# A change to a kernel

A Trainium2 kernel in Tile. Each change is traced through the code before it is run; then its result is given, and at the end why.

## The inputs

The reference program's inputs, by name, type and shape:

~~~text
x: float32 [12500, 128]
src: int32 [212500]
dst: int32 [212500]
edge_attr_16: float32 [212500, 16]
edge_attr_9: float32 [212500, 9]
edge_weight: float32 [212500]
edge_weight1: float32 [212500, 1]
L0_gnn_W: float32 [128, 128]
L0_gnn_W_e: float32 [4, 16]
L0_gnn_a: float32 [4, 64]
L0_gnn_ln_scale: float32 [128]
L0_gnn_ln_bias: float32 [128]
L1_gnn_W: float32 [128, 128]
L1_gnn_b: float32 [128]
L2_gnn_weights: float32 [5, 32, 32]
L3_gnn_W_l: float32 [128, 128]
L3_gnn_b_l: float32 [128]
L3_gnn_W_r: float32 [128, 128]
L3_gnn_gamma: float32 [128]
L3_gnn_beta: float32 [128]
~~~

## The kernel

This version passes the check below. Parts that the changes do not touch are left out, as marked.

~~~python
import math
from contextlib import ExitStack
import numpy as np
import concourse.bass as bass
import concourse.tile as tile
from concourse import bass_isa, mybir
from concourse.bass import ds
from concourse.masks import make_identity
from concourse._compat import with_exitstack
F = mybir.dt.float32
I = mybir.dt.int32
B16 = mybir.dt.bfloat16
AF = mybir.ActivationFunctionType
ALU = mybir.AluOpType
AX = mybir.AxisListType
DVE = mybir.EngineType.DVE
SP = mybir.EngineType.SP
PSUM = bass.MemoryType.PSUM
DRAM = bass.MemoryType.DRAM
NOSYNC = mybir.DependencyInfo(mybir.DependencyClass.NoSync, mybir.DependencyReason.DATA)
P = 128
T = 8
GE = P * T
W = 128
H = 4
# ... lines 26 to 29 left out
K = SG * T
SH = 64
HALO = 40
L = K + 2 * HALO
PADF = SH + HALO + 24
LAG = 7
NBK = 4
UN = 20
SL = 32
# ... lines 39 to 68 left out
def _real_cg(l1, l2, l3):
# ... lines 70 to 72 left out
    return [[[float(v) if abs(v) > 1e-9 else 0.0 for v in r] for r in m] for m in C]
@with_exitstack
def gnn_kernel(ctx: ExitStack, tc, x, src, dst, ef16, ef9, ew, W0, We0, a0, lns, lnb, W1, b1,
               W2, Wl, bl, Wr, gam, bet, out):
    nc = tc.nc
    N, D = x.shape
    E = src.shape[0]
    assert D == P
    NF, tail = divmod(E, GE)
    NG = NF + (tail > 0)
    NB = -(-N // P)
    LR = N - (NB - 1) * P
    AW = -(-max(NB * P, N + 1 + W) // 4) * 4
    W0_ = NB * 64 // 98 // NBK * NBK
    NW = NB - W0_
    G0 = E * W0_ * P // (N * GE) + 2
    GM = 8
    NS = (NB + XB + 1) * SL
# ... lines 91 to 96 stand in the diff
    dram = ctx.enter_context(tc.tile_pool(name="dram", bufs=1, space=DRAM))
    ctx.enter_context(nc.allow_non_contiguous_dma(reason="small parameters, once"))
    def load_edges(t, v, g0, g1, fill, k):
        full = min(g1, NF)
        if full > g0:
            nc.sync.dma_start(
                t[:, : full - g0, :],
                v[g0 * GE * k : full * GE * k].rearrange("(g p t) -> p g t", p=P, t=T * k))
        if g1 > NF:
            j, e0 = NF - g0, NF * GE
            rp, rem = divmod(tail, T)
            pool.memset(t[:, j, :], fill)
            if rp:
                nc.sync.dma_start(t[:rp, j, :], v[e0 * k : (e0 + rp * T) * k].rearrange("(p t) -> p t", t=T * k))
            if rem:
                nc.sync.dma_start(t[rp : rp + 1, j, : rem * k], v[None, (e0 + rp * T) * k : E * k])
    def rows(b0, nb):
        full = min(nb, NB - 1 - b0) if LR < P else nb
# ... lines 115 to 140 left out
    cps = ctx.enter_context(tc.tile_pool(name="cps", bufs=1, space=PSUM))
    iop = cps.tile([P, W], F, name="iop")
    vec.tensor_copy(iop, io)
    eps = cst.tile([P, 1], F, name="eps")
    pool.memset(eps, EPS)
    ones = cst.tile([P, P], F, name="ones")
    pool.memset(ones, 1.0)
    ident16 = cst.tile([P, P], B16, name="ident16")
    vec.tensor_copy(ident16, ident)
    wnode = cst.tile([P, NW], F, name="wnode")
    pool.iota(wnode, pattern=[[P, NW]], base=W0_ * P, channel_multiplier=0, allow_small_or_imprecise_dtypes=True)
    hexp = cst.tile([P, H, HD], F, name="hexp")
    pool.iota(hexp, pattern=[[1, H], [0, HD]], base=0, channel_multiplier=0, allow_small_or_imprecise_dtypes=True)
    vec.tensor_scalar(hexp, hexp, pcol, None, op0=ALU.is_equal)
    hexp = hexp.rearrange("p h d -> p (h d)")
    def bcast(v, name):
        t = cst.tile([P, D], F, name=name)
        nc.sync.dma_start(t, v[None, :].to_broadcast([P, D]))
# ... lines 159 to 169 stand in the diff
    NSG = NG // SG
    NK = -(-NB // NBK)
    done = [min(NG - 1, E * min(NBK * P * (k + 1), N) // (N * GE) + 2) for k in range(NK)]
    assert NG % SG == 0
    dpad = dram.tile([TOT], I, name="dpad")
    rel16 = dram.tile([NG * T, P], B16, name="rel16")
    with tc.tile_pool(name="ed", bufs=1) as ep:
        di = ep.tile([P, NG, T], I, name="di")
        load_edges(di, dst, 0, NG, N, 1)
        load_edges(si, src, 0, NG, 0, 1)
        df = ep.tile([P, NG, T], F, name="df")
        vec.tensor_copy(df, di)
        ends = ep.tile([1, max(PADF, TOT - PADF - E)], I, name="ends")
        vec.memset(ends, -1)
        nc.sync.dma_start(dpad[None, :PADF], ends[:, :PADF])
        ends2 = ep.tile([1, TOT - PADF - E], I, name="ends2")
# ... lines 186 to 199 left out
        vec.tensor_scalar(bad[1], seq[0], float(N), None, op0=ALU.is_lt)
# ... lines 201 to 203 left out
        vec.tensor_reduce(ext[:, 0, NG:], bad[0], AX.X, ALU.max)
        red = ep.tile([P, 2, NG + 1], F, name="red")
        pool.partition_all_reduce(red, ext, P, bass_isa.ReduceOp.max)
        base = ep.tile([P, NG], F, name="base")
        vec.tensor_scalar_mul(base, red[:, 1, :NG], -1.0)
        vec.tensor_copy(bi, base)
        vec.tensor_tensor(rel, df, base[:, :, None].to_broadcast([P, NG, T]), ALU.subtract)
        vec.tensor_scalar(widx, base, pcol, None, op0=ALU.add)
        span = ep.tile([P, NG], F, name="span")
        vec.tensor_tensor(span, red[:, 0, :NG], base, ALU.subtract)
# ... lines 214 to 220 stand in the diff
        vec.scalar_tensor_tensor(worst, red[:, 0, NG:], float(W), most, op0=ALU.mult, op1=ALU.max)
        least = ep.tile([P, NG], F, name="least")
        vec.memset(least, 0.0)
        for k, g in enumerate(done):
            if g + 1 < NG:
                vec.memset(least[:, g + 1 :], float(min(NBK * P * (k + 1), N)))
        vec.memset(least[:, G0:], float(W0_ * P))
        for k, g in enumerate(done):
            if g + 1 >= G0 and g + 1 < NG:
                vec.memset(least[:, g + 1 :], float(min(NBK * P * (k + 1), N)))
        vec.tensor_tensor(least, base, least, ALU.is_lt)
        UP = NG * T // P
        edge = ep.tile([P, 2, NW], F, name="edge")
        vec.tensor_copy(edge[:, 0, :], wnode)
        vec.tensor_scalar(edge[:, 1, :], wnode, float(P), float(N), op0=ALU.add, op1=ALU.min)
        below = ep.tile([P, 2, NW, UP], F, name="below")
        for k, at in enumerate((P - 1, 0)):
            unit = seq[0].rearrange("p (u e) -> p u e", e=P)[:, :, at]
            vec.tensor_tensor(below[:, k], unit[:, None, :].to_broadcast([P, NW, UP]),
                              edge[:, k, :, None].to_broadcast([P, NW, UP]), ALU.is_lt)
        units = ep.tile([P, 2, NW], F, name="units")
        vec.tensor_reduce(units, below, AX.X, ALU.add)
        with tc.tile_pool(name="bgp", bufs=1, space=PSUM) as pp:
            pun = pp.tile([P, 2, NW], F, name="pun")
            pe.matmul(pun.rearrange("p k w -> p (k w)"), ones, units.rearrange("p k w -> p (k w)"),
                      start=True, stop=True)
            vec.tensor_scalar(begin, pun[:, 0, :], float(P), float(E - UN * P), op0=ALU.mult, op1=ALU.min)
            vec.tensor_copy(units[:, 1, :], pun[:, 1, :])
            vec.tensor_tensor(units[:, 0, :], units[:, 1, :], pun[:, 0, :], ALU.subtract)
        vec.tensor_scalar(units[:, 0, :], units[:, 0, :], UN + 0.5, None, op0=ALU.is_gt)
# ... lines 251 to 256 stand in the diff
        vec.tensor_reduce(late, least, AX.X, ALU.max)
        vec.scalar_tensor_tensor(worst, late, float(W), worst, op0=ALU.mult, op1=ALU.max)
        vec.tensor_copy(rough, worst)
        relf = rel.rearrange("p g t -> p (g t)")
        with tc.tile_pool(name="edp", bufs=2, space=PSUM) as pp:
            for c in range(0, NG * T, P):
                n = min(P, NG * T - c)
                prl = pp.tile([P, P], F, name="prl")
                pe.transpose(prl[:n, :], relf[:, c : c + n], ident)
# ... lines 266 to 272 stand in the diff
    W1T = cst.tile([P, P], F, name="W1T")
    WlT = cst.tile([P, P], F, name="WlT")
    WrT = cst.tile([P, P], F, name="WrT")
    with tc.tile_pool(name="wt", bufs=2) as wp, tc.tile_pool(name="wtp", bufs=2, space=PSUM) as pp:
# ... lines 277 to 312 left out
    with tc.tile_pool(name="mx", bufs=1) as mp:
        slot = mp.tile([P, 1], F, name="slot")
# ... lines 315 to 322 left out
        for j in range(1, 9):
# ... lines 324 to 333 left out
            vec.tensor_scalar(here, which, float(j), None, op0=ALU.is_equal)
            vec.scalar_tensor_tensor(row, one, here, row, op0=ALU.mult, op1=ALU.add)
        for t in range(T):
            here = mp.tile([P, 1], F, name="here")
            vec.tensor_scalar(here, slot, float(t), None, op0=ALU.is_equal)
            vec.tensor_scalar(mixer[:, t * NY : (t + 1) * NY], row[: T * 9], here[: T * 9], None, op0=ALU.mult)
    lns_b, lnb_b, b1_b = bcast(lns, "lns_b"), bcast(lnb, "lnb_b"), bcast(b1, "b1_b")
    def column(v, name):
        t = cst.tile([P, 1], F, name=name)
# ... lines 343 to 345 left out
    ones16 = cst.tile([1, P], B16, name="ones16")
    vec.memset(ones16, 1.0)
    acc = cst.tile([P, AW], F, name="acc")
    tab0 = dram.tile([N, P + H], F, name="tab0")
    sdt = dram.tile([AW, 3 * H], B16, name="sdt")
    lgt = dram.tile([TOT, H], F, name="lgt")
# ... lines 352 to 358 stand in the diff
        st = sp.tile([P, nb, 6], F, name="st")
        mv = sp.tile([P, nb, 2], F, name="mv")
# ... lines 361 to 367 left out
        vec.reciprocal(rs, rs)
        h = sp.tile([P, nb, D], F, name="h")
# ... lines 370 to 379 left out
    def cols(k):
        return slice(k * NBK * P, k * NBK * P + min(NBK, NB - k * NBK) * P)
    def keep(sp, i, k, xv, parts=False):
        b0, nb = k * NBK, min(NBK, NB - k * NBK)
        store_rows(xtab[i], xv, b0, nb, D)
        t = sp.tile([P, nb, D], F, name="t")
        yield from norm(sp, xv, nb, t, parts)
        store_rows(htab[i], t, b0, nb, D)
    def node0(sp, pp, k):
        b0, nb = k * NBK, min(NBK, NB - k * NBK)
        xv = sp.tile([P, nb, D], F, name="xv")
        load_rows(xv, x, b0, nb)
        pa = pp.tile([P, nb, P], F, name="pa")
        for j in range(nb):
# ... lines 394 to 400 stand in the diff
            if n is None:
                yield
            else:
                o = n
        vec.tensor_tensor(o, o, lns_b[:, None, :].to_broadcast([P, nb, D]), ALU.mult)
        vec.tensor_tensor(o, o, lnb_b[:, None, :].to_broadcast([P, nb, D]), ALU.add)
        vec.tensor_tensor(xv, xv, o, ALU.add)
        yield from keep(sp, 0, k, xv)
    def node1(sp, pp, k):
        b0, nb = k * NBK, min(NBK, NB - k * NBK)
        xv = sp.tile([P, nb, D], F, name="xv")
        load_rows(xv, xtab[0], b0, nb)
        g = sp.tile([P, nb, P], F, name="g")
        act.activation(g.rearrange("p j n -> p (j n)"), acc[:, cols(k)], AF.Gelu_apprx_tanh)
        yield
        vec.memset(acc[:, cols(k)], 0.0)
        po = pp.tile([P, nb, D], F, name="pn")
# ... lines 418 to 426 left out
    def node2(sp, pp, k, split=True):
        b0, nb = k * NBK, min(NBK, NB - k * NBK)
# ... lines 429 to 441 left out
        store_rows(xtab[2], xv, b0, nb, D)
        t = sp.tile([P, nb, D], F, name="t")
        yield from norm(sp, xv, nb, t)
        yield
        t3 = sp.tile([P, nb, 3, D], B16, name="t3")
        act.copy(t3[:, :, 0, :], t)
        yield
        vec.tensor_tensor(t, t, t3[:, :, 0, :], ALU.subtract)
        act.copy(t3[:, :, 1, :], t)
        yield
        vec.tensor_tensor(t3[:, :, 2, :], t, t3[:, :, 1, :], ALU.subtract)
        store_rows(tab3, t3.rearrange("p j k d -> p j (k d)"), b0, nb, 3 * D)
# ... lines 454 to 470 stand in the diff
                pe.matmul(pt[:, j, :], tabS[:, b0 + j, i * P : (i + 1) * P], ident16, start=i == 0, stop=i == 2)
        yield
        hT = sp.tile([P, nb * P], F, name="hT")
        act.copy(hT, pt.rearrange("p j n -> p (j n)"))
        yield
        po = pp.tile([P, nb * P], F, name="pn")
        pe.matmul(po, WlT, am, start=True, stop=False)
        pe.matmul(po, WrT, hT, start=False, stop=True)
        yield
        act.activation(acc[:, cols(k)], po, AF.Identity, bias=bl_c)
        yield
        vec.bn_stats(stats[:, k, :], acc[:, b0 * P : b0 * P + n])
    def node3s(sp, pp, k, cnt, one, stats):
        b0, nb = k * NBK, min(NBK, NB - k * NBK)
        n = min(NBK * P, N - b0 * P)
        h = sp.tile([P, nb, D], F, name="h")
        load_rows(h, htab[2], b0, nb)
        pc = pp.tile([P, nb * P], F, name="pc", bufs=1)
# ... lines 489 to 493 left out
        am = sp.tile([P, nb * P], F, name="am")
        vec.tensor_scalar(am, pc, 1.0, None, op0=ALU.max)
# ... lines 496 to 502 left out
        pe.matmul(po, WlT, am, start=True, stop=False)
# ... lines 504 to 508 left out
    def closing(sp, pp, stats, ahead=1):
# ... lines 510 to 518 left out
        def rows3(k):
            b0, nb = k * NBK, min(NBK, NB - k * NBK)
# ... lines 521 to 523 left out
        xs = [rows3(k) for k in range(min(ahead, NK))]
        for k in range(NK):
            b0, nb = k * NBK, min(NBK, NB - k * NBK)
# ... lines 527 to 529 left out
            act.activation(z.rearrange("p j n -> p (j n)"), acc[:, cols(k)], AF.Identity, bias=sh, scale=sc)
            pz = pp.tile([P, nb, D], F, name="pz")
            for j in range(nb):
                pe.transpose(pz[:, j, :], z[:, j, :], ident)
            xv = xs[k]
            vec.tensor_tensor(xv, xv, pz, ALU.add)
            store_rows(out, xv, b0, nb, D)
    class Nodes:
        def __init__(self, make, delay):
            self.make, self.delay, self.next, self.going = make, delay, 0, []
        def step(self, g):
            while self.next < NK and done[self.next] + self.delay <= g:
                self.going.append(self.make(self.next))
                self.next += 1
            self.going = [w for w in self.going if next(w, "end") != "end"]
            return self.going or self.next < NK
    def gather(t, table, idx):
# ... lines 547 to 552 stand in the diff
            vec.tensor_tensor(s, iop[:, None, :].to_broadcast([P, T, W]), r[:, :, None].to_broadcast([P, T, W]),
                              ALU.is_equal)
        else:
            for t in range(T):
                vec.tensor_scalar(s[:, t, :], io, r[:, t : t + 1], wgt[:, t : t + 1], op0=ALU.is_equal, op1=ALU.mult)
        return s
    class Window:
        def __init__(self, engine=DVE, ordered=False):
# ... lines 561 to 575 stand in the diff
            vec.tensor_copy(sg, sel(si))
            wg = xp.tile([P, 1, T], F, name="wg")
            vec.tensor_copy(wg, sel(eww))
            rg = xp.tile([P, 1, T], F, name="rg")
            vec.tensor_copy(rg, sel(rel))
            bg = xp.tile([P, 1], I, name="bg")
            vec.tensor_copy(bg, sel(bi))
            ng = xp.tile([P, 1], I, name="ng")
            vec.tensor_copy(ng, sel(widx))
            got = stream(g, sg[:, 0, :], wg[:, 0, :])
            n = nc.values_load(xall[0:1, ds(g, 1)], min_val=0, max_val=AW // W + 1)
            with tc.For_i(0, n, 1):
                for _ in window(Window(), got, rg[:, 0, :], bg[0:1, :], ng):
                    pass
                vec.tensor_scalar(rg, rg, float(W), None, op0=ALU.subtract)
                vec.tensor_scalar(bg, bg, float(W), None, op0=ALU.add)
                vec.tensor_scalar(ng, ng, float(W), None, op0=ALU.add)
        if NF:
            with tc.For_i(0, NF, 1) as g:
                one(g)
        if tail:
            one(NF)
    def feature_stream(v, k, per, name, sp):
        held = {}
# ... lines 600 to 613 left out
    with tc.tile_pool(name="p0", bufs=2) as sp, tc.tile_pool(name="p0p", bufs=2, space=PSUM) as pp:
# ... lines 615 to 619 left out
        for b0, nb in batches(4):
# ... lines 621 to 629 left out
            act.copy(hT, pt)
            pw = pp.tile([P, 2, 512], F, name="pw")
            pwv = pw[:, :, : 2 * WN].rearrange("p a (c n) -> p a c n", n=WN)
# ... lines 633 to 636 left out
            for a in range(0, nb, 2):
                act.copy(tt[:, a : a + 2, :], pwv[:, a // 2, : min(2, nb - a), : P + H])
                vec.tensor_copy(sd[:, a : a + 2, :], pwv[:, a // 2, : min(2, nb - a), P + H :])
            s3 = sp.tile([P, nb, 3, H], B16, name="s3")
            for k in range(3):
                vec.tensor_copy(s3[:, :, k, :], sd)
                if k < 2:
# ... lines 644 to 649 stand in the diff
          tc.tile_pool(name="n0", bufs=2) as ns, tc.tile_pool(name="n0p", bufs=1, space=PSUM) as np_):
        NL = H * (L + 1)
        z0 = sp.tile([P, H], F, name="z0", bufs=1)
# ... lines 653 to 655 left out
        cut_m = sp.tile([P, H, L + 1], F, name="cut_m", bufs=1)
        cut_s = sp.tile([P, H, L + 1], F, name="cut_s", bufs=1)
        le = pp.tile([P, H, L + 1], F, name="le", bufs=1)
        up = pp.tile([P, NL], F, name="up", bufs=1)
        alp = pp.tile([P, 2, SG, T * H], F, name="alp", bufs=1)
        vec.memset(cut_m[:, :, L:], -LOW)
        vec.memset(cut_s[:, :, L:], 0.0)
# ... lines 663 to 669 stand in the diff
            e = feats(g)
            rb = sp.tile([P, T, P], B16, name="rb", bufs=3)
            nc.sync.dma_start(rb.rearrange("p t q -> p (t q)"),
                              rel16[g * T : (g + 1) * T, :].rearrange("t q -> (t q)")[None, :].to_broadcast([P, GE]))
            sdw = sp.tile([P, 3 * H], B16, name="sdw", bufs=4)
            n0 = breg.load(bi[0:1, g : g + 1])
            breg.end(nc.sync.dma_start(sdw, sdt[ds(n0, W), :]))
# ... lines 677 to 683 stand in the diff
            eT = sp.tile([P, P], F, name="eT")
            act.copy(eT, pt[:, :P])
            pew = pt[:, P : P + T * H]
            pe.matmul(pew, eT, WeB, start=True, stop=True)
            ST = sp.tile([P, T, P], B16, name="ST")
# ... lines 689 to 693 left out
            at = sp.tile([P, T, H], F, name="at")
            vec.tensor_reduce(at, psd.rearrange("p t k h -> p t h k"), AX.X, ALU.add)
            vec.tensor_tensor(at, at, X[:, :, P:], ALU.add)
            vec.scalar_tensor_tensor(at, at, 0.2, at, op0=ALU.mult, op1=ALU.max)
            vec.tensor_tensor(at, at, pew.rearrange("p (t h) -> p t h", h=H), ALU.add)
            a0_ = PADF + g * GE
            nc.sync.dma_start(lgt[a0_ : a0_ + GE, :].rearrange("(p t) h -> p t h", t=T), at)
# ... lines 701 to 709 stand in the diff
            vec.tensor_tensor(f[:n], d[:n, 1:], d[:n, :L], ALU.not_equal)
            fb = f[:n, None, :].to_broadcast([n, H, L])
            vec.tensor_scalar(cut_m[:n, :, :L], fb, -LOW, None, op0=ALU.mult)
            vec.tensor_scalar(cut_s[:n, :, :L], fb, 0.0, None, op0=ALU.is_equal)
            vec.tensor_copy(le[:n, :, :L], lt[:n].rearrange("p k h -> p h k"))
            vec.memset(le[:, :, L:], -LOW)
            cm, cs, lf = flat(cut_m)[:n], flat(cut_s)[:n], flat(le)[:n]
            vec.tensor_tensor_scan(up[:n], cm, lf, -LOW, op0=ALU.add, op1=ALU.max)
            mx = sp.tile([P, H, L + 1], F, name="mx", bufs=1)
# ... lines 719 to 721 left out
            vec.tensor_tensor(mx[:n, :, :L], le[:n, :, :L], mx[:n, :, :L], ALU.subtract)
            act.activation(le[:n, :, :L], mx[:n, :, :L], AF.Exp)
            yield
            vec.memset(le[:, :, L:], 0.0)
# ... lines 726 to 742 left out
            act.copy(ap[:, : g1 - g0, :], al[:, : g1 - g0, :])
            for g in range(g0, g1):
                alphas[g] = ap[:, g - g0, :].rearrange("p (t h) -> p t h", h=H)
        def spread_out(g):
            X, ev = xs.pop(g), alphas.pop(g)
# ... lines 748 to 752 left out
                              X[:, :, :P].rearrange("p t (h d) -> p t h d", h=H),
                              ev[:, :, :, None].to_broadcast([P, T, H, HD]), ALU.mult)
# ... lines 755 to 766 stand in the diff
            load(1)
            work = []
            nodes = Nodes(lambda k: node0(ns, np_, k), LAG + 2)
            g = -1
            while nodes.step(g := g + 1) or g < NG + LAG + 1:
                if g + 2 < NG:
                    load(g + 2)
                now = None
                if g < NG:
                    now = logits(g)
                    next(now)
                for w in work:
                    next(w)
                if 0 <= g - LAG - 1 < NG:
                    add_up(g - LAG - 1)
                if 0 <= g - LAG < NG:
                    spread_out(g - LAG)
# ... lines 784 to 797 left out
    class Slots:
# ... lines 799 to 822 left out
        def quad(self, i0, m):
# ... lines 824 to 828 left out
            for k in range(m):
                _, vals = nc.values_load_multi_w_load_instructions(
# ... lines 831 to 854 left out
                oh = sp.tile([P, UN, NB], B16, name="ohb")
# ... lines 856 to 908 left out
            R = 2 * NT + 1
            for k in range(m):
# ... lines 911 to 917 left out
                load = sp.tile([P, UN, R], B16, name="load")
# ... lines 919 to 929 left out
                vec.tensor_copy(lof[:, k, :], ps[:, :NT])
                vec.scalar_tensor_tensor(oversrc[:, i : i + 1], ps[:SL, 2 * NT :], float(P), lof[:SL, k, OT : OT + 1],
                                         op0=ALU.mult, op1=ALU.add)
                if k == m - 1:
                    pl = pq[: m * NT, 384:]
                    pe.transpose(pl, lof.rearrange("p m j -> p (m j)"), ident)
                yield
            lot = sp.tile([QW * NT, P], B16, name="lot")[: m * NT, :]
            vec.tensor_copy(lot, pl)
            nc.sync.dma_start(lo16[i0 * NT : (i0 + m) * NT, :], lot)
            yield
        def close(self):
            for _ in self.steps:
                pass
            w = self.sp.tile([P, 1], F, name="w1", bufs=1)
            vec.tensor_reduce(w, self.most, AX.X, ALU.max)
            pq = self.pp.tile([P, 512], F, name="pq", bufs=1)
            pe.transpose(pq[:1, :P], w, ident)
# ... lines 948 to 956 stand in the diff
        reg = Window(DVE, True)
        S, pags, X = {}, {}, {}
        nodes = Nodes(lambda k: node1(ns, np_, k), 3)
        slots = Slots(ss, sps)
        with tc.manual_schedule():
# ... lines 962 to 969 stand in the diff
                    reg.end(vec.tensor_tensor(acc[:, win], acc[:, win], pags.pop(g - 2), ALU.add))
                if 0 <= g - 1 < NG:
# ... lines 972 to 984 stand in the diff
            e = feats(g)
            py = pp.tile([P, 2, P], F, name="py")
            pe.transpose(py[: T * 9, 0, :], e, ident)
            eT = sp.tile([T * 9, P], F, name="eT")
            act.copy(eT, py[: T * 9, 0, :])
            pe.matmul(py[:, 1, : T * NY], eT, mixer, start=True, stop=True)
            return e.rearrange("p (t k) -> p t k", k=9), py[:, 1, : T * NY].rearrange("p (t k) -> p t k", k=NY)
        def stream2(g, idx, wgt):
            return rows2(idx), *mix(g)
        def window2(reg, got, r, b, nodes):
# ... lines 995 to 1023 left out
            R = sp.tile([P, 3, W], F, name="R")
            act.copy(R[:, :2, :], pag[:, :2, :])
            act.copy(R[: 3 * HD, 2, :], pag[: 3 * HD, 2, :])
# ... lines 1027 to 1030 left out
            yield
            win = ds(reg.load(b), W)
            reg.end(vec.tensor_tensor(acc[:, win], acc[:, win], po, ALU.add))
# ... lines 1034 to 1040 stand in the diff
            if k in going:
                next(going[k], None)
        with tc.manual_schedule():
            mixed[0] = mix(0)
            g = -1
            while nodes.step(g := g + 1) or g < NG + 3:
                if g < NG:
                    going[g] = window2(reg2, (rows2(si[:, g, :]), *mixed.pop(g)), rel[:, g, :],
                                       bi[0:1, g : g + 1], widx[:, g : g + 1])
                    step(g)
                if g + 1 < NG:
                    mixed[g + 1] = mix(g + 1)
# ... lines 1053 to 1057 left out
    def tabled(sp, pp, xb, tabS, pm, stats, make):
        PT = 7
        pieces = [(i, j, min(PT, NT - j)) for i in range(NW) for j in range(0, NT, PT)]
        ready, los = {}, {}
        def fetch(k):
            if k < len(pieces):
                i, j, n = pieces[k]
                los[k] = sp.tile([P, PT * P], B16, name="lob", bufs=3)
                nc.sync.dma_start(los[k][:, : n * P],
                                  lo16[i * NT + j : i * NT + j + n, :].rearrange("j s -> (j s)")[None, :]
                                  .to_broadcast([P, n * P]))
        def prepare(k):
            if k < len(pieces):
                i, j, n = pieces[k]
                a = sp.tile([P, PT * P], B16, name="oha")[:, : n * P]
                vec.tensor_scalar(a, los.pop(k)[:, : n * P], pcol, None, op0=ALU.is_equal)
                b = sp.tile([P, PT, W], B16, name="ohb")[:, :n, :]
                vec.tensor_tensor(b, iop[:, None, :].to_broadcast([P, n, W]),
# ... lines 1076 to 1088 stand in the diff
            w = (W0_ + i) * P
            vec.tensor_copy(acc[:, w : w + P], pm[:, 0, :])
        fetch(0)
        fetch(1)
        yield
        prepare(0)
        xo = last(0)
# ... lines 1096 to 1098 left out
        def scatter():
            x, b, pw, j = pend.pop(0)
            pe.matmul(pw, b, x, start=j == 0, stop=j == NT - 1)
# ... lines 1102 to 1109 stand in the diff
                    px = pp.tile([P, 3 * P], F, name="px", bufs=2)
                    for q in range(4):
                        c = 4 * j + q
                        if c != OV:
                            blk = c - (c > OV)
                            blk = blk if blk < NB else W0_ + i
                            pe.matmul(px[q * SL : (q + 1) * SL, :], a[:, jj * P + q * SL : jj * P + (q + 1) * SL],
# ... lines 1117 to 1137 stand in the diff
            while pend:
                scatter()
            e = finish(i, pw)
            next(e)
            ends.append(e)
            if (W0_ + i + 1) % NBK == 0 or i + 1 == NW:
                make((W0_ + i) // NBK)
        while ends:
            ends = [e for e in ends if next(e, "end") != "end"]
            yield
    with tc.tile_pool(name="l3", bufs=1) as lp:
        stats = lp.tile([P, NK, 6], F, name="stats")
        with (tc.tile_pool(name="t3", bufs=1) as tp, tc.tile_pool(name="e3", bufs=2) as sp,
# ... lines 1151 to 1157 stand in the diff
            X, S, sums, flat3, going = {}, {}, {}, {}, []
            nodes_at = [min(d, G0 - 1) + 6 for d in done[: W0_ // NBK]]
            first, last_ = 10, G0 - 1
            total = NW * NT
            with tc.manual_schedule():
                vec.tensor_tensor(relx, rel[:, G0 - GM : G0, :],
                                  bi[:, G0 - GM : G0, None].to_broadcast([P, GM, T]), ALU.add)
                vec.tensor_scalar(relx, relx, W0_ * P - 0.5, 4.0 * P, op0=ALU.is_gt, op1=ALU.mult)
                vec.tensor_tensor(relx, relx, rel[:, G0 - GM : G0, :], ALU.add)
                vec.memset(tabS[:, NB - 1 :, :], 0.0)
                full = NB - (LR < P)
                waiting = []
                windows3 = tabled(sp, pp, xb, tabS, pm, stats, waiting.append)
                g, count, nk, alive = -1, 0, 0, True
# ... lines 1172 to 1179 stand in the diff
                            nc.sync.dma_start(tabS[:, b : b + n, :],
                                              tab3[b * P : (b + n) * P, :].rearrange("(j p) d -> p j d", p=P))
                        if full < NB:
                            nc.sync.dma_start(tabS[:LR, full, :], tab3[full * P :, :])
                    if g < G0:
                        S[g] = one_hot(sp, relx[:, g - G0 + GM, :] if g >= G0 - GM else rel[:, g, :], dt=B16)
                    h = g - 3
                    if 0 <= h < G0:
                        win = ds(reg3.load(bi3[0:1, h : h + 1]), W)
                        reg3.end(vec.tensor_tensor(acc[:, win], acc[:, win], pm[:, 1, :], ALU.add))
                    h = g - 2
# ... lines 1191 to 1209 stand in the diff
                    while nk < len(nodes_at) and nodes_at[nk] <= g:
                        waiting.append(nk)
# ... lines 1212 to 1214 left out
                    going = [w for w in going if next(w, "end") != "end"]
        with tc.tile_pool(name="c3", bufs=3) as sp, tc.tile_pool(name="c3p", bufs=3, space=PSUM) as pp:
# ... lines 1217 to 1222 stand in the diff
            vec.memset(dm[:H, :], -1e9)
            vec.memset(acc, 0.0)
            hexp2 = dp.tile([32 + H, P], F, name="hexp2")
            nc.sync.dma_start(hexp2[32:, :], hexp[:H, :])
            with tc.tile_pool(name="e0s", bufs=1) as sp, tc.tile_pool(name="e0sp", bufs=1, space=PSUM) as pp:
                feats = feature_stream(ef16f, 16, 4, "ef", sp)
                def stream0(g, idx, wgt):
                    X = sp.tile([P, T, P + H], F, name="X")
                    gather(X, tab0, idx)
# ... lines 1232 to 1235 left out
                    act.copy(eT, pt[:, 0, :])
                    pe.matmul(pt[:, 1, : T * H], eT, WeB, start=True, stop=True)
                    ew_ = sp.tile([P, T, H], F, name="ew_")
                    act.copy(ew_.rearrange("p t h -> p (t h)"), pt[:, 1, : T * H])
                    return X, ew_
                def window0(reg, got, r, b, nodes):
                    X, ew_ = got
                    s3 = sp.tile([P, 3, H], B16, name="s3")
                    pool.indirect_dma_start(out=s3.rearrange("p k h -> p (k h)"), out_offset=None, in_=sdt[:, :],
                                            in_offset=bass.IndirectOffsetOnAxis(ap=nodes, axis=0))
# ... lines 1246 to 1257 left out
                    at = sp.tile([P, T, H1], F, name="at")
# ... lines 1259 to 1280 left out
                    win = ds(n0, W)
# ... lines 1282 to 1311 left out
                    dr = slice(32, 32 + H1)
                    vec.tensor_tensor(dm[dr, win], dm[dr, win], pfa[dr, 1, :], ALU.mult)
# ... lines 1314 to 1320 stand in the diff
                vec.reciprocal(dn, dn)
                for b in range(NB):
# ... lines 1323 to 1325 left out
                    vec.tensor_tensor(acc[:, c], acc[:, c], pf, ALU.mult)
        def stages(make, name):
            with tc.tile_pool(name=name, bufs=1) as ns, tc.tile_pool(name=name + "p", bufs=1, space=PSUM) as np_:
                for k in range(NK):
                    for _ in make(ns, np_, k):
                        pass
        def plain(table, weighted, cnt=None):
            with tc.tile_pool(name="es", bufs=1) as sp, tc.tile_pool(name="esp", bufs=1, space=PSUM) as pp:
                def stream(g, idx, wgt):
                    X = sp.tile([P, T, P], F, name="X")
                    gather(X, table, idx)
                    return X, wgt
                def window(reg, got, r, b, nodes):
# ... lines 1339 to 1343 left out
                    win = ds(reg.load(b), W)
                    if cnt is not None:
                        for t in range(T):
                            pe.matmul(pag[:1, 1, :], ones[:, :1], S[:, t, :], start=t == 0, stop=t == T - 1)
# ... lines 1348 to 1360 stand in the diff
            vec.memset(cnt, 0.0)
            plain(htab[2], False, cnt)
            stats = lp.tile([P, NK, 6], F, name="stats")
# ... lines 1364 to 1369 stand in the diff
def kernel(**inputs):
    import concourse.bacc as _bacc
# ... lines 1372 to 1374 left out
    for name in _INS:
        a = np.ascontiguousarray(inputs[name])
        arrays[f"in_{name}_dram"] = a
        args.append(nc.dram_tensor(f"in_{name}_dram", a.shape, mybir.dt.from_np(a.dtype), kind="ExternalInput").ap())
    out = nc.dram_tensor("out_0_dram", inputs["x"].shape, F, kind="ExternalOutput").ap()
# ... lines 1380 to 1383 left out
~~~

## The check

Each version is built for the chip and then run in the instruction-level simulator with its race detector on. The run must end, and the outputs must be finite and agree with the reference within bounds. A version can fail by a data race, a semaphore race, a deadlock, NaN or inf, wrong values, a read of memory that it has not written, or a refusal by the build. The simulator fills memory that was never written with NaN and refuses most reads of bytes that still belong to an earlier tile. Tile gives a tile its slot at its first write; tiles of one tag take their slots in the order in which the code first writes them, while other ready work may be reordered; a deadlock over slots is found when the kernel is built.

## Change 1, to the kernel above

~~~diff
--- before.py
+++ after.py
@@ -91,6 +91,8 @@
     NT = NS // P
     OV = NB // 4 * 4
     OT = OV // 4
+    BM = W0_ * P + 2 * W
+    CW = BM + W
     assert NS % P == 0
     vec, act, pool, pe = nc.vector, nc.scalar, nc.gpsimd, nc.tensor
     cst = ctx.enter_context(tc.tile_pool(name="cst", bufs=1))
@@ -159,11 +161,12 @@
         return t
     si = cst.tile([P, NG, T], I, name="si")
     rel = cst.tile([P, NG, T], F, name="rel")
-    eww = cst.tile([P, NG, T], F, name="eww")
     bi = cst.tile([P, NG], I, name="bi")
     widx = cst.tile([P, NG], I, name="widx")
     xall = cst.tile([P, NG], I, name="xall")
     rough = cst.tile([P, 1], I, name="rough")
+    relc = cst.tile([P, NW, NT], F, name="relc")
+    oversrc = cst.tile([SL, NW], I, name="oversrc")
     begin = cst.tile([P, NW], I, name="begin")
     bi3 = cst.tile([P, NG], I, name="bi3")
     TOT = PADF + NG * GE + P
@@ -214,7 +217,7 @@
         vec.tensor_copy(xall, span)
         vec.tensor_scalar(xall, xall, 7, None, op0=ALU.logical_shift_right)
         vec.tensor_scalar(xall, xall, 1.0, None, op0=ALU.add)
-        vec.tensor_scalar(bi3, base, float(W0_ * P + 2 * W), None, op0=ALU.min)
+        vec.tensor_scalar(bi3, base, float(BM), None, op0=ALU.min)
         most = ep.tile([P, 1], F, name="most")
         vec.tensor_reduce(most, span, AX.X, ALU.max)
         worst = ep.tile([P, 1], F, name="worst")
@@ -251,6 +254,8 @@
         many = ep.tile([P, 1], F, name="many")
         vec.tensor_reduce(many, units[:, 0, :], AX.X, ALU.max)
         vec.scalar_tensor_tensor(worst, many, float(W), worst, op0=ALU.mult, op1=ALU.max)
+        vec.tensor_scalar(many, base[:, G0 - 1 : G0], BM + 0.5, None, op0=ALU.is_gt)
+        vec.scalar_tensor_tensor(worst, many, float(W), worst, op0=ALU.mult, op1=ALU.max)
         vec.tensor_scalar(many, red[:, 0, G0 - GM - 1 : G0 - GM], W0_ * P - 0.5, None, op0=ALU.is_gt)
         vec.scalar_tensor_tensor(worst, many, float(W), worst, op0=ALU.mult, op1=ALU.max)
         late = ep.tile([P, 1], F, name="late")
@@ -266,7 +271,6 @@
                 rl = ep.tile([P, P], B16, name="rl", bufs=2)
                 vec.tensor_copy(rl[:n, :], prl[:n, :])
                 nc.sync.dma_start(rel16[c : c + n, :], rl[:n, :])
-    load_edges(eww, ew.rearrange("e o -> (e o)"), 0, NG, 0.0, 1)
     ef16f = ef16.rearrange("e f -> (e f)")
     ef9f = ef9.rearrange("e f -> (e f)")
     WE = cst.tile([P, P + 2 * H], F, name="WE")
@@ -352,7 +356,7 @@
     alt = dram.tile([TOT, H], F, name="alt")
     tab3 = dram.tile([N, 3 * P], B16, name="tab3")
     lo16 = dram.tile([NW * NT, P], B16, name="lo16")
-    cnt16 = dram.tile([1, AW], B16, name="cnt16")
+    cnt16 = dram.tile([1, CW], B16, name="cnt16")
     htab = [dram.tile([N, P], F, name=f"htab{i}") for i in range(3)]
     xtab = [dram.tile([N, P], F, name=f"xtab{i}") for i in range(3)]
     def norm(sp, t, nb, out, parts=False):
@@ -394,7 +398,7 @@
             pe.transpose(pa[:, j, :], acc[:, (b0 + j) * P : (b0 + j + 1) * P], ident)
         yield
         vec.memset(acc[:, cols(k)], 0.0)
-        o = sp.tile([P, nb, D], F, name="o")
+        o = sp.tile([P, nb, D], F, name="o", bufs=1)
         act.activation(o, pa, AF.Gelu)
         yield
         for n in norm(sp, o, nb, None):
@@ -454,17 +458,19 @@
     def node3(sp, pp, k, tabS, stats):
         b0, nb = k * NBK, min(NBK, NB - k * NBK)
         n = min(NBK * P, N - b0 * P)
-        cn = sp.tile([1, nb * P], B16, name="cn")
-        nc.sync.dma_start(cn, cnt16[:, cols(k)])
-        yield
-        pc = pp.tile([P, nb * P], F, name="pct")
-        pe.matmul(pc, ones16, cn, start=True, stop=True)
-        yield
-        am = sp.tile([P, nb * P], F, name="am")
-        vec.tensor_scalar(am, pc, 1.0, None, op0=ALU.max)
-        vec.reciprocal(am, am)
-        yield
-        vec.tensor_tensor(am, acc[:, cols(k)], am, ALU.mult)
+        am = acc[:, cols(k)]
+        if b0 < W0_:
+            cn = sp.tile([1, nb * P], B16, name="cn")
+            nc.sync.dma_start(cn, cnt16[:, cols(k)])
+            yield
+            pc = pp.tile([P, nb * P], F, name="pct")
+            pe.matmul(pc, ones16, cn, start=True, stop=True)
+            yield
+            am = sp.tile([P, nb * P], F, name="am")
+            vec.tensor_scalar(am, pc, 1.0, None, op0=ALU.max)
+            vec.reciprocal(am, am)
+            yield
+            vec.tensor_tensor(am, acc[:, cols(k)], am, ALU.mult)
         pt = pp.tile([P, nb, P], F, name="pct")
         for j in range(nb):
             for i in range(3):
@@ -547,6 +553,13 @@
         for s in range(T):
             pool.indirect_dma_start(out=t[:, s, :], out_offset=None, in_=table[:, :],
                                     in_offset=bass.IndirectOffsetOnAxis(ap=idx[:, s : s + 1], axis=0))
+    def gather_apart(sp, table, idx, bufs):
+        ts = []
+        for s in range(T):
+            ts.append(sp.tile([P, table.shape[1]], table.dtype, name="X", bufs=bufs))
+            pool.indirect_dma_start(out=ts[-1], out_offset=None, in_=table[:, :],
+                                    in_offset=bass.IndirectOffsetOnAxis(ap=idx[:, s : s + 1], axis=0))
+        return ts
     def one_hot(sp, r, wgt=None, dt=F):
         s = sp.tile([P, T, W], dt, name="oh")
         if wgt is None:
@@ -561,15 +574,15 @@
             self.ends = []
             self.engine = engine
             self.ordered = ordered
-        def load(self, b):
-            ins, vals = nc.values_load_multi_w_load_instructions(b, engines=(self.engine,), min_val=0, max_val=AW - W)
+        def load(self, b, most=AW - W):
+            ins, vals = nc.values_load_multi_w_load_instructions(b, engines=(self.engine,), min_val=0, max_val=most)
             if len(self.ends) >= 2 and not self.ordered:
                 for i in ins:
                     tc.add_manual_dep(i.ins, self.ends[-2].ins.name, NOSYNC, reason="registers")
             return vals[0]
         def end(self, i):
             self.ends.append(i)
-    def sweep(xp, stream, window):
+    def sweep(xp, stream, window, eww):
         def one(g):
             sel = (lambda a: a[:, ds(g, 1)])
             sg = xp.tile([P, 1, T], I, name="sg")
@@ -644,6 +657,9 @@
                     vec.tensor_tensor(sd, sd, s3[:, :, k, :], ALU.subtract)
             store_rows(tab0, tt, b0, nb, P + H)
             store_rows(sdt, s3.rearrange("p j k h -> p j (k h)"), b0, nb, 3 * H)
+    early = ExitStack()
+    eww = early.enter_context(tc.tile_pool(name="ewp", bufs=1)).tile([P, NG, T], F, name="eww")
+    load_edges(eww, ew.rearrange("e o -> (e o)"), 0, NG, 0.0, 1)
     H1 = H + 1
     vec.memset(acc, 0.0)
     with (tc.tile_pool(name="e0", bufs=2) as sp, tc.tile_pool(name="e0p", bufs=2, space=PSUM) as pp,
@@ -663,7 +679,7 @@
         flat = lambda t: t.rearrange("p h k -> p (h k)")
         breg, areg = Window(SP, True), Window(DVE, True)
         loads, xs, alphas, sums = {}, {}, {}, {}
-        cnt = sp.tile([1, AW], B16, name="cnt", bufs=1)
+        cnt = sp.tile([1, CW], B16, name="cnt", bufs=1)
         vec.memset(cnt, 0.0)
         feats = feature_stream(ef16f, 16, 4, "ef", sp)
         def load(g):
@@ -677,7 +693,7 @@
             loads[g] = e, rb, sdw
         def logits(g):
             e, rb, sdw = loads.pop(g)
-            X = xs[g] = sp.tile([P, T, P + H], F, name="X", bufs=LAG + 3)
+            X = xs[g] = sp.tile([P, T, P + H], F, name="X", bufs=LAG + 5)
             gather(X, tab0, si[:, g, :])
             pt = pp.tile([P, P + T * H + T * 3 * H], F, name="pt")
             pe.transpose(pt[:, :P], e, ident)
@@ -701,9 +717,9 @@
         def weights(i):
             n = P if i < NSG else SH // K
             c = PADF + i * SG * GE - SH
-            d = sp.tile([P, L + 1], I, name="d")
+            d = sp.tile([P, L + 1], I, name="d", bufs=1)
             nc.sync.dma_start(d[:n], windows(dpad, c - HALO - 1, n, K, L + 1))
-            lt = sp.tile([P, L, H], F, name="lt")
+            lt = sp.tile([P, L, H], F, name="lt", bufs=1)
             nc.sync.dma_start(lt[:n].rearrange("p k h -> p (k h)"),
                               windows(lgt, (c - HALO) * H, n, K * H, L * H))
             f = sp.tile([P, L], F, name="f", bufs=1)
@@ -755,12 +771,15 @@
             pag = sums[g] = pp.tile([P, 2, W], F, name="pag", bufs=1)
             for t in range(T):
                 pe.matmul(pag[:, 0, :], msg[:, t, :], S[:, t, :], start=t == 0, stop=t == T - 1)
-            for t in range(T):
+            for t in range(T if g < G0 else 0):
                 pe.matmul(pag[:1, 1, :], ones[:, :1], S[:, t, :], start=t == 0, stop=t == T - 1)
         def add_up(g):
-            win = ds(areg.load(bi[0:1, g : g + 1]), W)
             p = sums.pop(g)
-            vec.tensor_tensor(cnt[:, win], cnt[:, win], p[:1, 1, :], ALU.add)
+            if g < G0:
+                win = ds(areg.load(bi3[0:1, g : g + 1], BM), W)
+                vec.tensor_tensor(cnt[:, win], cnt[:, win], p[:1, 1, :], ALU.add)
+            else:
+                win = ds(areg.load(bi[0:1, g : g + 1]), W)
             areg.end(vec.tensor_tensor(acc[:, win], acc[:, win], p[:, 0, :], ALU.add))
         with tc.manual_schedule():
             load(0)
@@ -948,9 +967,6 @@
             vec.tensor_reduce(w[:1], pq[:1, :P], AX.X, ALU.max)
             vec.tensor_scalar(w[:1], w[:1], SL - 0.5, float(W), op0=ALU.is_gt, op1=ALU.mult)
             vec.tensor_tensor(rough[:1], rough[:1], w[:1], ALU.max)
-    kept = ctx.enter_context(tc.tile_pool(name="kept", bufs=1))
-    relc = kept.tile([P, NW, NT], F, name="relc")
-    oversrc = kept.tile([SL, NW], I, name="oversrc")
     with (tc.tile_pool(name="e1", bufs=3) as sp, tc.tile_pool(name="e1p", bufs=2, space=PSUM) as pp,
           tc.tile_pool(name="n1", bufs=2) as ns, tc.tile_pool(name="n1p", bufs=1, space=PSUM) as np_,
           tc.tile_pool(name="so", bufs=2) as ss, tc.tile_pool(name="sop", bufs=1, space=PSUM) as sps):
@@ -962,8 +978,7 @@
             g = -1
             while nodes.step(g := g + 1) or g < NG + 2:
                 if g < NG:
-                    X[g] = sp.tile([P, T, P], F, name="X", bufs=4)
-                    gather(X[g], htab[0], si[:, g, :])
+                    X[g] = gather_apart(sp, htab[0], si[:, g, :], 12 * T)
                     S[g] = one_hot(sp, rel[:, g, :], eww[:, g, :])
                 if 0 <= g - 2 < NG:
                     win = ds(reg.load(bi[0:1, g - 2 : g - 1]), W)
@@ -972,13 +987,14 @@
                     p = pags[g - 1] = pp.tile([P, W], F, name="pag")
                     s, r = S.pop(g - 1), X.pop(g - 1)
                     for t in range(T):
-                        pe.matmul(p, r[:, t, :], s[:, t, :], start=t == 0, stop=t == T - 1)
+                        pe.matmul(p, r[t], s[:, t, :], start=t == 0, stop=t == T - 1)
                 slots.step(1 + g % 2)
             slots.close()
-    def layer2(sp, pp):
+    early.close()
+    def layer2(sp, pp, deep=4):
         feats = feature_stream(ef9f, 9, 4, "ef", sp)
         def rows2(idx):
-            X = sp.tile([P, T, P], F, name="X", bufs=4)
+            X = sp.tile([P, T, P], F, name="X", bufs=deep)
             gather(X, htab[1], idx)
             return X
         def mix(g):
@@ -1034,7 +1050,7 @@
         return rows2, mix, stream2, window2
     with (tc.tile_pool(name="e2", bufs=3) as sp, tc.tile_pool(name="e2p", bufs=2, space=PSUM) as pp,
           tc.tile_pool(name="n2", bufs=2) as ns, tc.tile_pool(name="n2p", bufs=1, space=PSUM) as np_):
-        rows2, mix, _, window2 = layer2(sp, pp)
+        rows2, mix, _, window2 = layer2(sp, pp, 11)
         nodes = Nodes(lambda k: node2(ns, np_, k), 4)
         reg2, mixed, going = Window(DVE, True), {}, {}
         def step(k):
@@ -1076,13 +1092,18 @@
                                   relc[:, i, j : j + n, None].to_broadcast([P, n, W]), ALU.is_equal)
                 ready[k] = a, b
         def last(i):
-            xo = sp.tile([P, 3 * P], B16, name="xo")
-            pool.indirect_dma_start(out=xo[:SL, :], out_offset=None, in_=tab3[:, :],
+            xo = sp.tile([P, 3 * P + 1], B16, name="xo")
+            vec.memset(xo[:, 3 * P :], 1.0)
+            pool.indirect_dma_start(out=xo[:SL, : 3 * P], out_offset=None, in_=tab3[:, :],
                                     in_offset=bass.IndirectOffsetOnAxis(ap=oversrc[:, i : i + 1], axis=0))
             return xo
         def finish(i, pw):
             s = sp.tile([P, P], F, name="s3", bufs=1)
-            vec.tensor_reduce(s, pw.rearrange("p (k f) -> p f k", k=3), AX.X, ALU.add)
+            vec.tensor_reduce(s, pw[:, : 3 * P].rearrange("p (k f) -> p f k", k=3), AX.X, ALU.add)
+            r = sp.tile([P, 1], F, name="r3", bufs=1)
+            vec.tensor_scalar(r, pw[:, 3 * P :], 1.0, None, op0=ALU.max)
+            vec.reciprocal(r, r)
+            vec.tensor_scalar(s, s, r, None, op0=ALU.mult)
             yield
             pe.transpose(pm[:, 0, :], s, ident)
             yield
@@ -1102,8 +1123,6 @@
         for i in range(NW):
             pw = None
             for jp in range(0, NT, PT):
-                fetch(k + 2)
-                prepare(k + 1)
                 a, b = ready.pop(k)
                 for jj in range(pieces[k][2]):
                     j = jp + jj
@@ -1117,21 +1136,24 @@
                                       tabS[:, blk, :], start=True, stop=True)
                     if j == OT:
                         x = xo
-                        act.copy(x[SL : 2 * SL, :], px[SL : 2 * SL, :])
-                        act.copy(x[2 * SL :, :], px[2 * SL :, :])
+                        act.copy(x[SL : 2 * SL, : 3 * P], px[SL : 2 * SL, :])
+                        act.copy(x[2 * SL :, : 3 * P], px[2 * SL :, :])
                         if i + 1 < NW:
                             xo = last(i + 1)
                     else:
                         x = xb[n_x % len(xb)]
                         n_x += 1
-                        act.copy(x, px)
+                        act.copy(x[:, : 3 * P], px)
                     if len(pend) == 2:
                         scatter()
                     if pw is None:
                         while pend and pend[0][3]:
                             scatter()
-                        pw = pp.tile([P, 3 * P], F, name="pw", bufs=1)
+                        pw = pp.tile([P, 3 * P + 1], F, name="pw", bufs=1)
                     pend.append((x, b[:, jj, :], pw, j))
+                    if jj == 2:
+                        fetch(k + 2)
+                        prepare(k + 1)
                     ends = [e for e in ends if next(e, "end") != "end"]
                     yield
                 k += 1
@@ -1151,7 +1173,9 @@
               tc.tile_pool(name="e3p", bufs=1, space=PSUM) as pp,
               tc.tile_pool(name="n3", bufs=1) as ns, tc.tile_pool(name="n3p", bufs=1, space=PSUM) as np_):
             tabS = tp.tile([P, NB, 3 * P], B16, name="tabS")
-            xb = [tp.tile([P, 3 * P], B16, name=f"xb{i}") for i in range(4)]
+            xb = [tp.tile([P, 3 * P + 1], B16, name=f"xb{i}") for i in range(4)]
+            for t in xb:
+                vec.memset(t[:, 3 * P :], 1.0)
             relx = tp.tile([P, GM, T], F, name="relx")
             pm = pp.tile([P, 4, P], F, name="pm")
             reg3 = Window(DVE, True)
@@ -1172,8 +1196,7 @@
                 while g < G0 + 8 or alive or going or waiting:
                     g += 1
                     if g < G0:
-                        X[g] = sp.tile([P, T, 3 * P], B16, name="X", bufs=3)
-                        gather(X[g], tab3, si[:, g, :])
+                        X[g] = gather_apart(sp, tab3, si[:, g, :], 36)
                     if g == 0:
                         for b in range(0, full, 14):
                             n = min(14, full - b)
@@ -1191,19 +1214,17 @@
                     if 0 <= h < G0:
                         flat3[h] = sp.tile([P, P], F, name="f3")
                         vec.tensor_reduce(flat3[h], sums.pop(h).rearrange("p (k f) -> p f k", k=3), AX.X, ALU.add)
-                    if alive and g >= first:
-                        goal = total if g >= last_ else total * (g - first + 1) // (last_ - first + 1)
-                        while alive and (count < goal or goal == total):
-                            alive = next(windows3, "end") != "end"
-                            count += 1
-                            if g >= last_ and count % 8 == 0:
-                                break
                     h = g - 1
                     if 0 <= h < G0:
                         p = sums[h] = pp.tile([P, 3 * P], F, name="pg")
                         s, r = S.pop(h), X.pop(h)
-                        for t in range(T):
-                            pe.matmul(p, s[:, t, :], r[:, t, :], start=t == 0, stop=t == T - 1)
+                    for t in range(T):
+                        if 0 <= h < G0:
+                            pe.matmul(p, s[:, t, :], r[t], start=t == 0, stop=t == T - 1)
+                        goal = total * (T * (g - first) + t + 1) // (T * (last_ - first + 1))
+                        while alive and count < min(goal, total + T):
+                            alive = next(windows3, "end") != "end"
+                            count += 1
                     h = g - 2
                     if 0 <= h < G0:
                         pe.transpose(pm[:, 1, :], flat3.pop(h), ident)
@@ -1217,6 +1238,9 @@
             closing(sp, pp, stats, 12)
     coarse = nc.values_load(rough[0:1, 0:1], min_val=0, max_val=2 * N)
     with tc.If(coarse > W - 1):
+        general = ExitStack()
+        eww = general.enter_context(tc.tile_pool(name="ewp2", bufs=1)).tile([P, NG, T], F, name="eww2")
+        load_edges(eww, ew.rearrange("e o -> (e o)"), 0, NG, 0.0, 1)
         with tc.tile_pool(name="dm", bufs=1) as dp:
             dm = dp.tile([32 + H1, AW], F, name="dm")
             vec.memset(dm, 0.0)
@@ -1314,7 +1338,7 @@
                     vec.tensor_tensor(dm[dr, win], dm[dr, win], pag[dr, 1, :], ALU.add)
                     vec.tensor_tensor(acc[:, win], acc[:, win], pfa[:, 0, :], ALU.mult)
                     reg.end(vec.tensor_tensor(acc[:, win], acc[:, win], pag[:, 0, :], ALU.add))
-                sweep(sp, stream0, window0)
+                sweep(sp, stream0, window0, eww)
             with tc.tile_pool(name="e0n", bufs=1) as sp, tc.tile_pool(name="e0np", bufs=2, space=PSUM) as pp:
                 dn = dm[32 : 32 + H, :]
                 vec.tensor_scalar(dn, dn, 1e-9, None, op0=ALU.add)
@@ -1348,13 +1372,14 @@
                         vec.tensor_tensor(cnt[:, win], cnt[:, win], pag[:1, 1, :], ALU.add)
                     reg.end(vec.tensor_tensor(acc[:, win], acc[:, win], pag[:, 0, :], ALU.add))
                     yield
-                sweep(sp, stream, window)
+                sweep(sp, stream, window, eww)
         stages(node0, "s0")
         vec.memset(acc[:, NB * P :], 0.0)
         plain(htab[0], True)
         stages(node1, "s1")
         with tc.tile_pool(name="es2", bufs=1) as sp, tc.tile_pool(name="es2p", bufs=1, space=PSUM) as pp:
-            sweep(sp, *layer2(sp, pp)[2:])
+            _, _, stream2, window2 = layer2(sp, pp)
+            sweep(sp, stream2, window2, eww)
         stages(lambda sp, pp, k: node2(sp, pp, k, False), "s2")
         with tc.tile_pool(name="s3", bufs=1) as lp:
             cnt = lp.tile([1, AW], F, name="cnt")
@@ -1364,6 +1389,7 @@
             stages(lambda sp, pp, k: node3s(sp, pp, k, cnt, ones[:1, :], stats), "s3n")
             with tc.tile_pool(name="sc", bufs=1) as sp, tc.tile_pool(name="scp", bufs=1, space=PSUM) as pp:
                 closing(sp, pp, stats)
+        general.close()
 _INS = ["x", "src", "dst", "edge_attr_16", "edge_attr_9", "edge_weight1", "L0_gnn_W", "L0_gnn_W_e", "L0_gnn_a",
         "L0_gnn_ln_scale", "L0_gnn_ln_bias", "L1_gnn_W", "L1_gnn_b", "L2_gnn_weights", "L3_gnn_W_l", "L3_gnn_b_l",
         "L3_gnn_W_r", "L3_gnn_gamma", "L3_gnn_beta"]
~~~

### Trace

1. Hunks in order.
 - `BM`, `CW` are constants.
 - `eww` leaves `cst`; `relc`, `oversrc` enter it.
 - `bi3` uses `BM`; a new check on `base[:, G0-1:G0]` feeds `worst`.
 - `cnt16`/`cnt` shrink to `CW`.
 - `o`, `d`, `lt` drop to one buffer; e0 `X` grows to `LAG + 5`.
 - `node3` divides only for `b0 < W0_`.
 - `gather_apart` makes eight tiles of tag `X`; `load` takes `most`; `sweep` takes `eww`.
 - `early` pool holds `eww` over e0 and e1.
 - `spread_out`/`add_up` count only for `g < G0`.
 - e1 and e3 use `gather_apart` (96 and 36 slots); e2 `X` has 11.
 - `xo`, `xb`, `pw` gain a column; `finish` divides; `fetch`/`prepare` move to `jj == 2`; window steps are spread over `t`.
 - The general path opens its own `eww2`.

2. Sizes. NB near 98 fits the 64/98 split; UN=20 fits about 16 edges a node. As an example take N=12500, E=200000: NG=196, W0_=64, NW=34, G0=130, BM=8448, CW=8576, AW=12632. NT is 25 if XB is 1.

3. Does `cnt[:, win]` leave its tile? `areg.load(bi3[0:1, g : g + 1], BM)` gives at most 8448, and 8448+128 = 8576 = CW. Closed. The writer of `cnt16` is in left-out lines; both sides now have the same width.

4. Is `acc[:, win]` with `bi3` the right window? It equals `bi` while base ≤ BM. Bases follow sorted edges, so the check on group 129 covers all earlier ones; a failure raises `worst` and sends the work to the general path, which clears `acc`. Groups from 130 use `bi`.

5. Are counts complete for nodes below 8192? `vec.memset(least[:, G0:], float(W0_ * P))` already rejects any group ≥ G0 with a lower base. `node3` reads `cnt16[:, cols(k)]` only for k ≤ 15, at most column 8192. The row `pag[:1, 1, :]` is not written for g ≥ 130, and `add_up` does not read it there.

6. The count in `pw[:, 3 * P :]`. It adds 1 for every slot whose `relc` matches a node. Could an empty slot match? Its packing is partly left out. `vec.tensor_copy(lof[:, k, :], ps[:, :NT])` keeps the raw low index, as `oversrc` also needs it raw, so an empty slot with lo 0 would select row 0 of a table block. The passing sum is right only if `relc` excludes such slots, and that same exclusion keeps the count right. The ones are written: `vec.memset(t[:, 3 * P :], 1.0)` for each `xb`, and `xo` in full height in `last`; the copies now stop at `: 3 * P`.

7. Operand legality. `pw` is 385 fp32 = 1540 bytes, inside one 2 KiB bank, as the Trainium skill's PSUM page demands of a matmul output. The VectorE `tensor_scalar` reads one PSUM tensor. `r` is [P,1] and multiplies destination nodes on partitions, before the transpose; right axis.

8. `prepare(k + 1)` at `jj == 2`. Slots of `oha`/`ohb`: two. Piece k uses one, k+1 needs the slot of k-1. At jj=0 of piece k, `pend` holds the last two of k-1; one scatter goes, at jj=1 the other. At jj=2 no pending matmul holds a `b` of k-1, so the slot frees without waiting on later code. With NT=25, pieces are 7, 7, 7, 4, so each reaches jj=2 and `ready.pop(k+1)` finds its entry. First trip: `prepare(0)` precedes the loop, `fetch(2)` and `prepare(1)` come at jj=2. `lob` holds three: k+1, k+2 and one spare.

9. Step count, for the example with NT=25: total=850, first=10, last_=129, denominator 960. At g=9, t=7 the goal is 0; at g=10, t=1 it is 1; at g=129, t=7 it is 850. Needed nexts: 2 + 850 loop yields, two for `ends`, one to stop, 855. The cap is 858 and the goal reaches 855 at x=966, that is g=130, t=5. The outer loop ends.

10. Does `node3` now read `acc` before `finish` writes it, since three yields are gone for `b0 >= W0_`? `make` only appends to `waiting`. The matmul with `am` follows two yields (transposes, `hT`), so two outer iterations. `finish` needs two more generator steps, and about seven run per iteration. For the last window the copy comes at step 854, x=965, still in g=130. The write is emitted first; Tile orders the rest. Windows 64 to 66 also receive group additions, masked to zero by `relx`.

11. Interleaving matmuls between the eight of `pg`: `px`, `pw` and `pm` are other tiles, in other banks, so `start` flags do not clear `pg`'s bits (PSUM page). PE takes them in order.

12. Gather slots. e1: groups g and g-1 are live, 16 of 96. e3: 16 of 36. Each group's matmuls come in the next iteration, so no slot waits on its own successor. e0 `X` and e2 `X` only grow.

13. `d`, `lt` with one slot: both are consumed before the first printed yield (`not_equal`, `tensor_copy` to `le`). The next DMA waits on earlier VectorE work.

14. done[23]=194 and done[24]=195, so two `node0` generators overlap, one step apart. Trip: 23 issues its Gelu at g=204; at 205 it enters `norm`, then 24 issues its Gelu into the same slot. That waits for the last read of o(23), made when `h` is formed. If `norm` has one yield, after its ScalarE square root, that root is queued before Gelu(24), and VectorE forms `h` at 206 with nothing in between needing a later ScalarE instruction: it closes. A second yield before the root would put the root behind Gelu(24) and form a cycle. The yields are in left-out lines. Printed generators yield after ScalarE before VectorE and not the other way (`vec.tensor_tensor(t...)` then `act.copy`), which favours the first form.

15. Space. e0: +3536 (`relc`, `oversrc`), +8448 (`X`), -8112 (`cnt`), -2048, -452, -1792 = -420 bytes. e1 grows 32 KiB, e2 about 22 KiB net, e3 about 3 KiB net; these totals cannot be formed from the printed lines.

16. Pool nesting: `early` opens after p0 closes and closes after e1; `kept` no longer sits between. `general` closes inside the `If`. `eww` is loaded before `one_hot` reads it, `eww2` before each `sweep`.

17. Forecast. No certain fault. The riskiest changed access is the new Gelu write into the single `o`, closed if the root precedes it on ScalarE; next is e1/e2 space. The new reads of `acc` close at step 10. A pass is likelier.

Verdict before the run: it passes the check (chance of passing: 74 in 100).

### Result

The version passed the check. It also gave the right result on a Trainium2 chip.

## Why change 1 passed

A near version deadlocked:

~~~text
DeadlockException: Deadlock detected!
Tile ohb_62914 (needed by I-62915, InstTensorTensor from kernel.py::1091) is waiting for a slot of tag 'ohb' (without tag= or offset=, a tile's tag is its name) of pool 'e3' (bufs=2); all of that tag's slots are held by ohb_62739, ohb_62799.
Tile pg_62974 (needed by I-62975, InstMatmult from kernel.py::1222) is waiting for a slot of tag 'pg' (without tag= or offset=, a tile's tag is its name) of pool 'e3p' (bufs=1); all of that tag's slots are held by pg_62859.
[cut]
~~~

From that version to this one:

~~~diff
--- before.py
+++ after.py
@@ -1124,6 +1124,4 @@
             pw = None
             for jp in range(0, NT, PT):
-                fetch(k + 2)
-                prepare(k + 1)
                 a, b = ready.pop(k)
                 for jj in range(pieces[k][2]):
@@ -1154,4 +1152,7 @@
                         pw = pp.tile([P, 3 * P + 1], F, name="pw", bufs=1)
                     pend.append((x, b[:, jj, :], pw, j))
+                    if jj == 2:
+                        fetch(k + 2)
+                        prepare(k + 1)
                     ends = [e for e in ends if next(e, "end") != "end"]
                     yield
~~~

The easiest place to break is the slot hand-over of `ohb` (`bufs=2`) in `tabled`. `prepare(k + 1)` takes the slot of piece k-1, which frees only after the `scatter()` matmuls that read that piece's `b`.

In the near version `prepare(k + 1)` stood at the top of the piece, while `pend` could still hold two matmuls of piece k-1. Their `scatter()` calls came after it in code, one in the same generator step (jj=0) and one in the next (jj=1), and an outer iteration can begin between them. VectorE then meets the `ohb` write before the `tensor_reduce` of `flat3`, which frees `pg`. TensorE meets the next `pg` matmul before the remaining scatter. So `ohb` waits for the scatter, the scatter for `pg`, `pg` for the reduction, and the reduction for `ohb`. The message names both tags, with `ohb` held by two tiles and `pg` by `pg_62859`. The middle links are likely, since the rest is cut.

`if jj == 2:` keeps this version right. In each piece after a window's first, jj=0 and jj=1 each call `scatter()` at `len(pend) == 2`, so both old reads precede the new write in code. Across windows, `while pend:` empties the list.

The deciding rule, from the code and the message, is that a slot's releasing reads must not stand behind work that waits on its next write.

The trace in hindsight. The forecast was right. Step 8 decided it: "the slot frees without waiting on later code". It did not follow the cycle through `pg` that the near run shows.

Step 8 is false in "At jj=0 of piece k, pend holds the last two of k-1" for the first piece of each window: `while pend:` has emptied it, so it holds zero. The conclusion stands.

Step 14 guessed the yields of `norm`, step 6 the slot packing, and step 3 left the writer of `cnt16` to unseen lines; step 15 left the e1 and e2 totals open. The pass settles the build doubts, space and the single `o` slot, and the values in the runs made.

To carry over. When one-hot building is interleaved with another pipeline under `manual_schedule`, check that no matmul reading the slot's old tile stands behind work that waits on its refill, and follow both engine queues across an iteration boundary.
